# A change to a kernel

A Trainium2 kernel in raw Bass. Each change is traced through the code before it is run; then its result is given, and at the end why.

## The inputs

From the reference program:

~~~python
kernel_name = 'mk_gnn_ffn_d4_gnn_r16_c24d12'
~~~

The reference program's inputs, by name, type and shape:

~~~text
x: float32 [3125, 256]
src: int32 [53125]
dst: int32 [53125]
edge_attr_64: float32 [53125, 64]
edge_weight: float32 [53125]
L0_gnn_W: float32 [256, 256]
L0_gnn_b: float32 [256]
L0_gnn_a_src: float32 [1, 8, 32]
L0_gnn_a_trg: float32 [1, 8, 32]
L0_ffn_Wr: float32 [256, 8]
L0_ffn_br: float32 [8]
L0_ffn_W1: float32 [8, 256, 512]
L0_ffn_b1: float32 [8, 512]
L0_ffn_W2: float32 [8, 512, 256]
L0_ffn_b2: float32 [8, 256]
L0_ffn_gamma: float32 [256]
L0_ffn_beta: float32 [256]
L1_gnn_weight: float32 [256, 256]
L1_ffn_router_w1: float32 [256, 128]
L1_ffn_router_b1: float32 [128]
L1_ffn_router_w2: float32 [128, 6]
L1_ffn_router_b2: float32 [6]
L1_ffn_expert_w1: float32 [6, 256, 256]
L1_ffn_expert_b1: float32 [6, 256]
L1_ffn_expert_w2: float32 [6, 256, 256]
L1_ffn_expert_b2: float32 [6, 256]
L1_ffn_expert_w3: float32 [6, 256, 256]
L1_ffn_expert_b3: float32 [6, 256]
L2_gnn_W1: float32 [256, 256]
L2_gnn_b1: float32 [256]
L2_gnn_W2: float32 [256, 256]
L2_gnn_b2: float32 [256]
L2_gnn_W3: float32 [256, 256]
L2_gnn_b3: float32 [256]
L2_ffn_router_w: float32 [32, 256]
L2_ffn_router_b: float32 [32]
L2_ffn_W1: float32 [32, 256, 64]
L2_ffn_b1: float32 [32, 64]
L2_ffn_W2: float32 [32, 64, 256]
L2_ffn_b2: float32 [32, 256]
L3_gnn_W1: float32 [320, 256]
L3_gnn_b1: float32 [256]
L3_gnn_W2: float32 [256, 256]
L3_gnn_b2: float32 [256]
L3_gnn_Wg: float32 [320, 256]
L3_gnn_bg: float32 [256]
L3_gnn_gamma: float32 [256]
L3_gnn_beta: float32 [256]
L3_ffn_gamma: float32 [256]
L3_ffn_beta: float32 [256]
L3_ffn_Wr: float32 [256, 8]
L3_ffn_br: float32 [8]
L3_ffn_W1: float32 [8, 256, 512]
L3_ffn_b1: float32 [8, 512]
L3_ffn_W2: float32 [8, 512, 256]
L3_ffn_b2: float32 [8, 256]
~~~

## The kernel

This version passes the check below. Parts that the changes do not touch are left out, as marked.

~~~python
from contextlib import ExitStack
import concourse.bass as bass
from concourse import mybir
F32 = mybir.dt.float32
I32 = mybir.dt.int32
F32R = mybir.dt.float32r
ALU = mybir.AluOpType
ACT = mybir.ActivationFunctionType
X = mybir.AxisListType.X
RMAX = bass.bass_isa.ReduceOp.max
P = 128
NT = 25
# ... lines 13 to 15 left out
EC = 128
# ... lines 17 to 19 left out
KD = D // 128
# ... lines 21 to 70 left out
        self.added = sig("added")
# ... lines 72 to 124 left out
def build_in(nc, io, out, ctx):
# ... lines 126 to 134 left out
    ident = sb("ident", [128, 128])
# ... lines 136 to 144 left out
    ps = ctx.enter_context(nc.psum_tensor("ps", [128, 8, 512], F32))
# ... lines 146 to 250 left out
    def normalize(tag, src, gamma=None, beta=None, to_xn=False, to_featT=False, table=None, scale=None, add_to_x=False, count=0):
        with ExitStack() as c:
# ... lines 253 to 257 left out
            with nc.Block() as block:
# ... lines 259 to 353 left out
                def _(pe):
                    def body(i, first):
                        for j in range(RING):
# ... lines 357 to 360 left out
                            for k in range(KD):
                                mm = nc.tensor.transpose(ps[:, j, k * P:(k + 1) * P], stage[0:P, j, k * 128:(k + 1) * 128], ident[0:P, 0:P])
# ... lines 363 to 417 left out
    def turn_row(pe, t, bank):
# ... lines 419 to 421 left out
        for k in range(KD):
            mm = nc.tensor.transpose(ps[:, bank + t % 2, k * 128:(k + 1) * 128], xn[:, t, k * 128:(k + 1) * 128], ident[:])
# ... lines 424 to 427 left out
    def tiles(load, turn_weights, pe_ops, dve_ops, per, sp_rows=None, feat=featT, extra=False, count=0):
# ... lines 429 to 431 left out
        with nc.Block() as block:
# ... lines 433 to 463 left out
            def _(pe):
                if NL:
                    pe.wait_ge(g.loaded.sem, g.loaded.at(16 * NL))
                for w, (d, s, rows) in enumerate(turn_weights):
                    if w >= 2:
                        pe.wait_ge(g.pe_step.sem, g.pe_step.at(w - 1))
                    nc.tensor.transpose(ps[0:128, 6 + w % 2, 0:rows], s, ident[0:rows, 0:rows]).then_inc(g.turned.sem, 1)
# ... lines 471 to 520 left out
    def begin(hst, own, shift, top, zeros, sums):
# ... lines 522 to 529 left out
        with ExitStack() as c:
# ... lines 531 to 549 left out
            with nc.Block() as block:
                @block.gpsimd
                def _(pool):
# ... lines 553 to 559 left out
                    nc.gpsimd.affine_select(out=ident[:], in_=ones[:], pattern=[[-1, 128]], compare_op=ALU.is_equal,
# ... lines 561 to 711 left out
                def _(pe):
                    pe.wait_ge(g.pool_step.sem, g.pool_step.at(2))
                    for n in range(NT + 2):
                        if n < NT:
# ... lines 716 to 718 left out
                            for k in range(KD):
                                mm = nc.tensor.transpose(ps[:, n % RING, k * P:(k + 1) * P], stage[:, n % RING, k * 128:(k + 1) * 128], ident[:])
# ... lines 721 to 755 left out
    def att_pass(own, hst, shift, top, sums, zeros):
        LOTS = AL
        with ExitStack() as c:
# ... lines 759 to 769 left out
            EB, AB, BANKS = 0, 2, 6
# ... lines 771 to 775 left out
            with nc.Block() as block:
# ... lines 777 to 804 left out
                def _(dve):
                    nc.vector.memset(ps[:, AB:AB + BANKS, KD * EC:(KD + 1) * EC], 0.0).then_inc(g.added.sem, 1)
# ... lines 807 to 830 left out
                    def bank_of(h, j):
                        return AB + (ER * h + j) % BANKS
# ... lines 833 to 891 left out
                def _(pe):
# ... lines 893 to 900 left out
                    def products(m, i, h, first):
                        pe.wait_ge(g.one_hot.sem, g.one_hot.at(m + 1))
                        for j in range(ER):
# ... lines 904 to 906 left out
                            if first and s < BANKS:
                                pe.wait_ge(g.added.sem, g.added.at(3))
                            else:
                                pe.wait_ge(g.added.sem, g.added.at(3 + n - BANKS + 1))
                            bank = AB + s % BANKS
# ... lines 912 to 934 left out
    def early_number(pair):
        return 3 * (pair // 4) + pair % 4
    def late_pair(o):
        return 4 * o + 3
    def attributes_in(sp, eaT, q, pair):
        sp.dma_start(eaT[:, q % ER, :], io["edge_attr_64"][bass.ds(pair, 1)].rearrange("m p e -> p (m e)")).then_inc(attr_in[q % ER].sem, 16)
    def attributes_passed(count):
        for j in range(ER):
            attr_in[j].passed(16 * ((count - j + ER - 1) // ER))
    def attribute_products(pe, w1g, eaT, q, bank, ready):
        pe.wait_ge(attr_in[q % ER].sem, attr_in[q % ER].at(16 * (q // ER) + 16))
        for c in range(2):
            for h in range(2):
                r = slice(h * ATTR, (h + 1) * ATTR)
                mm = nc.tensor.matmul(ps[:, bank + h, c * D:(c + 1) * D], eaT[r, q % ER, :], w1g[r, c * D:(c + 1) * D], start=True, stop=True)
                if c == 1:
                    mm.then_inc(ready.sem, 1)
    def early_rows(q):
        return t_pre[EC * q:EC * (q + 1), :].rearrange("p (h f) -> p h f", h=2)
    def edge_pass(tag, table, weight):
        with ExitStack() as c:
            rows = sb(tag + "_rows", [EC, GR, D], F32, c)
            hot = sb(tag + "_hot", [EC, GR, EC], F32, c)
            w1g = sb(tag + "_w1g", [2 * ATTR, 2 * D], F32, c)
            eaT = sb(tag + "_eaT", [2 * ATTR, ER, EC], F32, c)
            kept = sb(tag + "_kept", [EC, KEPT, 2, 2 * D], F32, c)
            NL, LOTS = NCH // ER, GR // ER
            BANKS, AB = 6, 6
            with nc.Block() as block:
                @block.gpsimd
                def _(pool):
                    gathers(pool, table, rows, GR, g.agg_ready)
                @block.sync
                def _(sp):
                    attribute_weights(sp, w1g, g.loaded)
                    pairs = [p for p in range(PAIRS) if not is_late(p)]
                    for q in range(EARLY + 2):
                        if q < EARLY:
                            if q >= ER:
                                sp.wait_ge(g.pre_ready.sem, g.pre_ready.at(2 * (q - ER) + 2))
                            attributes_in(sp, eaT, q, pairs[q])
                        if q >= 2:
                            sp.wait_ge(g.hid_done.sem, g.hid_done.at(q - 1))
                            sp.dma_start(early_rows(q - 2), kept[:, (q - 2) % KEPT]).then_inc(slot_stored[(q - 2) % KEPT].sem, 16)
                    for j in range(KEPT):
                        sp.wait_ge(slot_stored[j].sem, slot_stored[j].at(16 * ((EARLY - j + KEPT - 1) // KEPT)))
                @block.scalar
                def _(act):
                    for l in range(EARLY):
                        if l >= KEPT:
                            act.wait_ge(slot_stored[l % KEPT].sem, slot_stored[l % KEPT].at(16 * (l // KEPT)))
                        act.wait_ge(g.pre_ready.sem, g.pre_ready.at(2 * l + 2))
                        nc.scalar.copy(kept[:, l % KEPT], ps[:, AB:AB + 2, :]).then_inc(g.hid_done.sem, 1)
                @block.vector
                def _(dve):
                    nc.vector.memset(featT[:], 0.0).then_inc(g.added.sem, 1)
                    dve.wait_ge(g.added.sem, g.added.at(1))
                    def one_hots(m, i, h, first):
                        for j in range(ER):
                            nc.vector.tensor_scalar(hot[:, ER * h + j, :], iota[:], dloc[:, bass.ds(ER * m + j, 1)],
                                                    weight[:, bass.ds(ER * m + j, 1)], ALU.is_equal, ALU.mult).then_inc(g.one_hot.sem, 1)
                    def add(m, i, h, first):
                        for j, b in enumerate(starts(dve, nc.vector, m)):
                            n = ER * m + j
                            dve.wait_ge(g.agg_ready.sem, g.agg_ready.at(n + 1))
                            dve.wait_ge(g.added.sem, g.added.at(1 + n))
                            f = featT[:, :, bass.ds(b, EC)]
                            nc.vector.tensor_tensor(f, f, ps[:, n % BANKS, 0:KD * EC].rearrange("p (k t) -> p k t", k=KD), ALU.add).then_inc(g.added.sem, 1)
                    steps(dve, NL, LOTS, [(LOTS - 1, one_hots), (0, add)])
                @block.tensor
                def _(pe):
                    pe.wait_ge(g.loaded.sem, g.loaded.at(16 * 4))
                    for n in range(NCH):
                        j = n % GR
                        if n % 2 == 0 and not is_late(n // 2):
                            q = early_number(n // 2)
                            if q > 0:
                                pe.wait_ge(g.hid_done.sem, g.hid_done.at(q))
                            attribute_products(pe, w1g, eaT, q, AB, g.pre_ready)
                        pe.wait_ge(gath[j].sem, gath[j].at(16 * (n // GR) + 16))
                        pe.wait_ge(g.one_hot.sem, g.one_hot.at(n + 1))
                        if n >= BANKS:
                            pe.wait_ge(g.added.sem, g.added.at(1 + n - BANKS + 1))
                        for k in range(KD):
                            lhs = rows[:, j, k * 128:(k + 1) * 128]
                            mm = nc.tensor.matmul(ps[:, n % BANKS, k * EC:(k + 1) * EC], lhs, hot[:, j, :], start=True, stop=True)
                        mm.then_inc(g.agg_ready.sem, 1)
        gathers_passed(GR)
        g.agg_ready.passed(NCH), g.one_hot.passed(NCH), g.added.passed(1 + NCH)
        g.loaded.passed(16 * 4), g.pre_ready.passed(2 * EARLY), g.hid_done.passed(EARLY), attributes_passed(EARLY)
        for j in range(KEPT):
            slot_stored[j].passed(16 * ((EARLY - j + KEPT - 1) // KEPT))
    def turn_back(extra_rows):
        def pe_ops(j, x):
            for k in range(KD):
                mm = nc.tensor.transpose(ps[0:P, j, k * 128:(k + 1) * 128], x[:, k, :], ident[:])
            if extra_rows:
                mm = nc.tensor.transpose(ps[0:P, j, D:D + EX], stage[0:EX, j, KD * P:KD * P + P], ident[0:EX, 0:EX])
            return mm
        return pe_ops
    def att_finish(sums, own, shift, top):
        with ExitStack() as c:
            den = sb("den", [P, 2, HEADS], F32, c)
            deg = sb("deg", [P, 2, NT], F32, c)
            o = sb("att_o", [P, 2, D], F32, c)
            def use(dve, n, j, c0):
                ch = g.chain.sem
                by_head = lambda ap: ap.rearrange("p (f h) -> p f h", h=HEADS)
                w = own[:, bass.ds(n, 1), :]
                nc.vector.tensor_tensor(den[:, 0, :], ps[0:P, j, D:D + HEADS], tile_of(shift, n), ALU.add).then_inc(ch, 1)
                nc.vector.tensor_copy(deg[:, 0, bass.ds(n, 1)], ps[0:P, j, D + HEADS:D + EX]).then_inc(ch, 1)
                nc.vector.tensor_tensor(by_head(o[:, 1, :]), by_head(tile_of(xn, n)), w.to_broadcast([P, HF, HEADS]), ALU.mult).then_inc(ch, 1)
                wait_chain(dve, c0 + 3)
                nc.vector.reciprocal(den[:, 1, :], den[:, 0, :]).then_inc(ch, 1)
                nc.vector.tensor_tensor(o[:, 1, :], o[:, 1, :], ps[0:P, j, 0:D], ALU.add).then_inc(ch, 1)
                wait_chain(dve, c0 + 5)
                nc.vector.tensor_tensor(o[:, 0, :].rearrange("p (h f) -> p f h", h=HEADS), by_head(o[:, 1, :]),
                                        den[:, 1, :].unsqueeze(1).to_broadcast([P, HF, HEADS]), ALU.mult).then_inc(ch, 1)
                wait_chain(dve, c0 + 6)
                nc.vector.tensor_tensor(tile_of(xres, n), tile_of(xres, n), o[:, 0, :], ALU.add).then_inc(ch, 1)
            flat = lambda t: t[:].rearrange("p t h -> p (t h)")
            with nc.Block() as block:
                @block.gpsimd
                def _(pool):
                    nc.gpsimd.partition_all_reduce(top[:, 1, 0:1], top[:, 0, 0:1], EC, RMAX).then_inc(g.pool_step.sem, 1)
                @block.vector
                def _(dve):
                    nc.vector.tensor_tensor(flat(own), flat(own), flat(shift), ALU.subtract).then_inc(g.chain.sem, 1)
                @block.scalar
                def _(act):
                    act.wait_ge(g.chain.sem, g.chain.at(1))
                    nc.scalar.activation(flat(own), flat(own), ACT.Exp)
                    act.wait_ge(g.pool_step.sem, g.pool_step.at(1))
                    nc.scalar.activation(flat(shift), flat(shift), ACT.Exp, bias=top[0:P, 1, 0:1], scale=-1.0).then_inc(g.act_step.sem, 1)
                @block.vector
                def _(dve):
                    dve.wait_ge(g.act_step.sem, g.act_step.at(1))
                    nc.vector.scalar_tensor_tensor(flat(shift), flat(shift), 1e-10, flat(own), ALU.mult, ALU.add)
            g.chain.passed(1), g.pool_step.passed(1), g.act_step.passed(1)
            tiles([], [], turn_back(True), use, 7, feat=sums, extra=True, count=42)
            with nc.Block() as block:
                @block.vector
                def _(dve):
                    nc.vector.tensor_scalar(deg[:, 1, :], deg[:, 0, :], 1.0, None, ALU.add).then_inc(g.chain.sem, 1)
                    dve.wait_ge(g.act_step.sem, g.act_step.at(1))
                    nc.vector.reciprocal(dinv[:], deg[:, 0, :]).then_inc(g.chain.sem, 1)
                @block.scalar
                def _(act):
                    act.wait_ge(g.chain.sem, g.chain.at(1))
                    nc.scalar.activation(deg[:, 0, :], deg[:, 1, :], ACT.Sqrt).then_inc(g.act_step.sem, 1)
            g.chain.passed(2), g.act_step.passed(1)
    def finish_sums(rw1, rb1, rw2, rb2, rh, L, E, many):
        RH = 128
        AB, ABANKS, ZB, HB, LB = 0, 3, 3, 5, 7
        NL = 5
        AHEAD = 2 * RING
        with ExitStack() as c:
            w = sb("fs_w", [128, KD, D], F32, c)
            with nc.Block() as block:
                @block.gpsimd
                def _(pool):
                    count_edges(pool, many)
                @block.sync
                def _(sp):
                    sp.dma_start(w[:], halves(io["L1_gnn_weight"])).then_inc(g.loaded.sem, 16)
                    sp.dma_start(rw1[:], halves(io["L1_ffn_router_w1"])).then_inc(g.loaded.sem, 16)
                    sp.dma_start(rw2[:], io["L1_ffn_router_w2"]).then_inc(g.loaded.sem, 16)
                    sp.dma_start(rb2[:], io["L1_ffn_router_b2"].partition_broadcast(P)).then_inc(g.loaded.sem, 16)
                    with nc.allow_non_contiguous_dma(reason="128 numbers"):
                        sp.dma_start(rb1[:], io["L1_ffn_router_b1"].rearrange("(p a) -> p a", a=1)).then_inc(g.loaded.sem, 16)
# ... lines 1105 to 1455 left out
    def edge_gated(gated, gb, gcol, bcol, wr, br):
# ... lines 1457 to 1461 left out
        with ExitStack() as c:
# ... lines 1463 to 1487 left out
            with nc.Block() as block:
# ... lines 1489 to 1526 left out
                def _(pe):
# ... lines 1528 to 1535 left out
                    def turn_pre(n, i, j, first):
                        wait_pre(pe, n)
                        for k in range(KD):
                            mm = nc.tensor.transpose(ps[:, j, k * EC:(k + 1) * EC], pre_of(n)[:, k * 128:(k + 1) * 128], ident[:])
# ... lines 1540 to 1626 left out
    def finish_gated(gb, gcol, bcol, wr, br, L, E):
        with ExitStack() as c:
            part = sb("fg_part", [P, RING, D], F32, c)
            ZB, LB = 5, 7
            with nc.Block() as block:
# ... lines 1632 to 1635 left out
                def _(pe):
                    def sums_back(t):
                        if t >= RING:
                            pe.wait_ge(g.msg_done.sem, g.msg_done.at(t - RING + 1))
                        for k in range(KD):
                            mm = nc.tensor.transpose(ps[:, t % RING, k * 128:(k + 1) * 128], featT[:, k, P * t:P * (t + 1)], ident[:])
# ... lines 1642 to 1770 left out
    def norm_route(w, bias, L, E):
# ... lines 1772 to 1774 left out
        with nc.Block() as block:
# ... lines 1776 to 1781 left out
            def _(pe):
                def unread(columns):
                    nc.tensor.matmul(ps[:, UB, 0:columns], ident[:], xres[:, 0:2, :].rearrange("p t d -> p (t d)")[:, 0:columns], start=True, stop=True)
# ... lines 1785 to 1969 left out
    def dispatch(tag, E, picks, work, take_row, put_row, expert, leads, TS, loads, many=0, place=None, wake=0):
# ... lines 1971 to 1973 left out
        with ExitStack() as c:
# ... lines 1975 to 2002 left out
            with nc.Block() as block:
# ... lines 2004 to 2023 left out
                def _(pe):
# ... lines 2025 to 2029 left out
                    for _n in range(WARM):
                        nc.tensor.matmul(ps[:, IB + 3, :], ident[:], xres[:, 0:2, :].rearrange("p t d -> p (t d)"), start=True, stop=True)
# ... lines 2032 to 2037 left out
                    for _n in range(wake):
                        nc.tensor.matmul(ps[:, IB + 3, :], ident[:], xres[:, 0:2, :].rearrange("p t d -> p (t d)"), start=True, stop=True)
# ... lines 2040 to 2106 left out
    def expert_tiles(E, TS, take_row, put_row, expert, leads, LD, hidden, last, every=0, affine=None, wake=0):
        stays = put_row is None
        NH = len(hidden)
        R = 4
# ... lines 2111 to 2136 left out
        with nc.Block() as block:
# ... lines 2138 to 2172 left out
            def _(pe):
                for _n in range(wake):
                    nc.tensor.matmul(ps[:, 7, :], ident[:], xres[:, 0:2, :].rearrange("p t d -> p (t d)"), start=True, stop=True)
                pe.wait_ge(g.experts_in.sem, g.experts_in.at(16 * LD))
                def turn(n, i, j, first):
# ... lines 2178 to 2180 left out
                    for k in range(KD):
                        mm = nc.tensor.transpose(ps[:, TB(j), k * P:(k + 1) * P], xd[:, j, 128 * k:128 * (k + 1)], ident[:])
# ... lines 2183 to 2199 left out
                def finish(n, i, j, first):
                    if wake and n == RI + R:
                        for _n in range(wake):
                            nc.tensor.matmul(ps[:, 7, :], ident[:], xres[:, 0:2, :].rearrange("p t d -> p (t d)"), start=True, stop=True)
# ... lines 2204 to 2339 left out
    def ffn0():
        E = 8
        CAP = float(-((-REAL * 5) // (4 * E)))
        with ExitStack() as c:
# ... lines 2344 to 2380 left out
            with nc.Block() as block:
# ... lines 2382 to 2391 left out
                def _(pe):
                    for j in range(2):
                        pe.wait_ge(wload[j].sem, wload[j].at(64))
                        mm = nc.tensor.transpose(ps[:, 0, 4 * j:4 * j + 4], b1rows[:, j, :], ident[0:4, 0:4])
# ... lines 2396 to 2564 left out
~~~

## The check

Each version is built for the chip and then run in the instruction-level simulator with its race detector on. The run must end, and the outputs must be finite and agree with the reference within bounds. A version can fail by a data race, a semaphore race, a deadlock, NaN or inf, wrong values, a read of memory that it has not written, or a refusal by the build. The simulator fills memory that was never written with NaN and refuses most reads of bytes that still belong to an earlier tile.

## Change 1, to the kernel above

~~~diff
--- before.py
+++ after.py
@@ -1019,6 +1019,7 @@
                             lhs = rows[:, j, k * 128:(k + 1) * 128]
                             mm = nc.tensor.matmul(ps[:, n % BANKS, k * EC:(k + 1) * EC], lhs, hot[:, j, :], start=True, stop=True)
                         mm.then_inc(g.agg_ready.sem, 1)
+                        nc.tensor.matmul(ps[:, n % BANKS, KD * EC:(KD + 1) * EC], ident[:], ident[:], start=True, stop=True)
         gathers_passed(GR)
         g.agg_ready.passed(NCH), g.one_hot.passed(NCH), g.added.passed(1 + NCH)
         g.loaded.passed(16 * 4), g.pre_ready.passed(2 * EARLY), g.hid_done.passed(EARLY), attributes_passed(EARLY)
~~~

### Trace

1. The diff has one hunk, in `edge_pass`, tensor block. After `mm.then_inc(g.agg_ready.sem, 1)` it adds one matmul per trip of `for n in range(NCH)`. It writes `ps[:, n % BANKS, KD * EC:(KD + 1) * EC]`, reads `ident[:]` twice, and touches no semaphore.

2. Shape and legality. `EC` is 128 and `KD = D // 128`; the definition of D is left out. `attribute_products` writes `c * D:(c + 1) * D` for c up to 1 inside a 512-column bank, so D is at most 256 and `KD` at most 2. With `KD` = 2 the new output is columns 256 to 383, 128 fp32 in one bank. `ident` is [128, 128], so stationary, moving and output shapes agree, both operands are in SBUF, and the target is PSUM. The operands are legal.

3. Is `ident` written before it is read? The `affine_select(out=ident[:], ...)` in `begin` fills it, and passing code such as `turn_back` uses it in transposes. No printed line of `edge_pass` writes it. In `norm_route` it already serves as a matmul operand beside `xres`. This closes.

4. Does `start=True` spoil an accumulation? It clears the written-bits of the whole bank. The real products of trip n use columns 0:128 and 128:256, each with `start=True, stop=True`, and nothing is added to them afterwards. Data bytes survive the clearing, and no value in 0:256 changes. DVE reads only `0:KD * EC`, so the identity values in 256:384 are never consumed there.

5. Trip 0 on PE: after the gather and one-hot waits, matmul k=0 writes bank 0 columns 0:128, and k=1 writes 128:256 and increments `agg_ready` to its value for 1. The new matmul follows with no wait and writes bank 0 columns 256:384. On DVE, `add` waits `agg_ready.at(1)` and `added.at(1)`, the latter met by the memset of `featT`. It then reads `ps[:, 0, 0:256]` into `tensor_tensor`.

6. What orders the new write against that read? The increment sits on the k=1 matmul, which completes before the new one, since matmuls complete in program order. DVE is therefore released while the added matmul is still to run or running. No increment follows the added matmul in that trip, and no PE wait separates it from the k=1 matmul. Nothing makes it wait for DVE, or DVE for it.

7. Middle trip, n = 6: PE waits `added.at(1 + 6 - 6 + 1)` = `at(2)`, so the read of chunk 0 from bank 0 is finished before the products of trip 6 begin. The new matmul of trip 6 again comes after the increment to 7, while DVE may be reading bank 0 for chunk 6. The recycle wait guards the previous tenant only. Trip 7 has the same shape in bank 1.

8. Do disjoint columns rescue it? The Trainium skill's "PSUM — Partial Sum Buffer" states that a TensorE write and a VectorE read in the same bank and 32-partition quadrant collide even at disjoint columns, and that guarding must go by bank and quadrant. Both accesses span 128 partitions, so all four quadrants are shared. In the printed lines before the change, each access of PE to bank n % 6 is covered by either the `agg_ready` increment or the `added` wait. The new access is the one outside both.

9. Could some later increment order it by chance? The `agg_ready` increment of trip n+1 completes after the added matmul of trip n, but `add` for chunk n waits only for `n + 1`. DVE may lag in practice, with PE ahead by up to six chunks, yet no wait requires it. When the gathers pace the loop, DVE is already waiting at `agg_ready` and its read starts just as the added matmul streams.

10. Last trip, n = NCH - 1: the added matmul carries no increment, and the last `add` may overlap it in the same way. How a block's end orders the next block is not printed. The semaphore totals `agg_ready.passed(NCH)` and `added.passed(1 + NCH)` stay correct, so neither a hang nor a semaphore race arises.

11. Banks 6 and 7, used by `attribute_products` and the scalar copy, are untouched because `n % BANKS` stays within 0 to 5.

12. Weighing: values, counts and operands hold. The one fault is the unordered TensorE write into the bank DVE reads, present from the first chunk and in every trip. The forecast is a data race reported as a PSUM bank conflict. The remaining doubt is whether the detector compares banks or only bytes; by bytes alone the version would pass.

Verdict before the run: it fails with a data race (chance of passing: 14 in 100).

### Result

The version failed with a data race.

~~~text
PsumBankConflict: PSUM bank conflict (core 0): DVE READ(ps) and the earlier PE WRITE(ps) both use PSUM bank 0, partitions 0-31, and nothing orders them: the earlier instruction is PE instruction #2212 and engine DVE is only synchronized with PE instructions through #2211.
Prior Instruction I-23205 :  PE Matmult out=[dt.float32@ps_set+256:[[4096, 128], [1, 128]]] in=[dt.float32@ident_set:[[128, 128], [1, 128]], dt.float32@ident_set:[[128, 128], [1, 128]]] start_tensor_calc=True stop_tensor_calc=True tile_size=(128, 128) tile_position=(0, 0) 
Current Instruction I-19780 : DVE TensorTensor out=[dt.float32@featT_set:R[DVE_tmp_19783][[6656, 128], [3328, 2], [1, 128]]] in=[dt.float32@featT_set:R[DVE_tmp_19783][[6656, 128], [3328, 2], [1, 128]], dt.float32@ps_set:[[4096, 128], [1, 256]]] op=AluOpType.add  update:S[added]++1
~~~

## Trying a fix

Step 6 found it: PE #2212, writing `ps_set+256`, is the added matmul; #2211 carries the `agg_ready` increment, and DVE's 256-column read waits only for that. The repair puts the added write before the release; incrementing `agg_ready` on the added matmul does so without a new wait.

~~~diff
--- before.py
+++ after.py
@@ -1019,6 +1019,6 @@
                             lhs = rows[:, j, k * 128:(k + 1) * 128]
                             mm = nc.tensor.matmul(ps[:, n % BANKS, k * EC:(k + 1) * EC], lhs, hot[:, j, :], start=True, stop=True)
+                        mm = nc.tensor.matmul(ps[:, n % BANKS, KD * EC:(KD + 1) * EC], ident[:], ident[:], start=True, stop=True)
                         mm.then_inc(g.agg_ready.sem, 1)
-                        nc.tensor.matmul(ps[:, n % BANKS, KD * EC:(KD + 1) * EC], ident[:], ident[:], start=True, stop=True)
         gathers_passed(GR)
         g.agg_ready.passed(NCH), g.one_hot.passed(NCH), g.added.passed(1 + NCH)
~~~

Matmuls complete in program order, so one increment on the last of the three releases DVE after all writes to bank `n % BANKS`. The `added` wait before the products still guards reuse of the bank. `agg_ready` rises once per trip, so `passed(NCH)` holds. Clearing written-bits leaves the finished products' data intact. The remaining risk is a left-out later block that depends on columns 256 to 383; none printed does. Chance of passing: 94 in 100.

The patched version passed the check.

The run confirms that the bank conflict is gone and that the counts and values still hold; the patched version was not run on a chip. The patch cures the fault: the added matmul stays, and its write now comes before DVE's release. Given up is the overlap of that matmul with DVE's read of the same bank, which was the fault itself. The printed code shows no other place to mend.

## Why change 1 failed

The rule that decides comes from the Trainium skill's "PSUM — Partial Sum Buffer": two engines must be kept apart by bank and quadrant, not by bytes. Before the change, the last PE write of a trip carried the increment, and the recycle wait held back the next write to that bank.

By that page a chip would be harmed too when the accesses overlap: it raises an error, and colliding reads mostly return wrong data.

The trace in hindsight. Steps 6 and 8 decided it, and both hold: the increment sits on the product before the added matmul, and the hazard counts by bank and quadrant. Step 2 inferred `KD` at most 2 from a left-out D, and the 2 blocks of 128 in the message's `featT` operand confirm 2. Step 12 doubted whether the detector compares banks or only bytes; the message settles that it compares bank and partitions. Step 10 rested on the unprinted end of a block, which the runs leave open. The patched version passed, so the check finds no other fault in what the patch keeps.

To carry over. When a matmul is added to a bank and quadrant that another engine accesses, check that it is ordered against each such access, even if its columns are never read. Where no drain or barrier stands between the two and a matmul's increment is what releases the other engine, not a chain through a third engine: for an access that follows, that increment must come on it or on a later matmul; for an access that precedes, it must stand after the wait for that access.
